# A change to a kernel

A Trainium2 kernel in raw Bass. Each change is traced through the code before it is run; then its result is given, and at the end why.

## The inputs

From the reference program:

~~~python
kernel_name = 'mk_flamingo_gated_d1_seqx_r4_3ad7b4'
~~~

The reference program's inputs, by name, type and shape:

~~~text
x: float32 [32, 100, 256]
ctx_1024: float32 [32, 361, 256]
mask_BxSxS2_bf1: bool [32, 100, 361]
g_xattn: float32 [1]
g_ffn: float32 [1]
L0_xattn_Wq: float32 [256, 256]
L0_xattn_bq: float32 [256]
L0_xattn_Wk: float32 [256, 256]
L0_xattn_bk: float32 [256]
L0_xattn_Wv: float32 [256, 256]
L0_xattn_bv: float32 [256]
L0_xattn_Wo: float32 [256, 256]
L0_xattn_bo: float32 [256]
L0_ffn_q_w: float32 [1024, 256]
L0_ffn_k_w: float32 [1024, 256]
L0_ffn_v_w: float32 [64, 256, 128]
L0_ffn_o_w: float32 [64, 128, 256]
L0_ffn_sel_v_w: float32 [64, 256]
L0_ffn_sel_o_w: float32 [64, 256]
L0_ffn_route_scale: float32 [1]
~~~

## The kernel

This version passes the check below. Parts that the changes do not touch are left out, as marked.

~~~python
from contextlib import ExitStack
import concourse.bass as bass
from concourse import mybir
F32 = mybir.dt.float32
F16 = mybir.dt.float16
U8 = mybir.dt.uint8
ALU = mybir.AluOpType
ACT = mybir.ActivationFunctionType
AX = mybir.AxisListType.X
NB, SQ, SK, D = 32, 100, 361, 256
T = NB * SQ
P = 128
NT = T // P
# ... lines 14 to 22 left out
H, E, PD = 8, 8, 128
HE = H * E
WS = 64.0
# ... lines 26 to 29 left out
def at_least(eng, sem, value):
    if not isinstance(value, int) or value > 0:
        eng.wait_ge(sem, value)
# ... lines 33 to 61 left out
class Store:
    def __init__(self, nc, ctx):
        self.nc, self.ctx = nc, ctx
    def sbuf(self, name, shape, dt=F32):
        return self.ctx.enter_context(self.nc.sbuf_tensor(name, shape, dt))
    def psum(self, name, shape):
        return self.ctx.enter_context(self.nc.psum_tensor(name, shape, F32))
    def sem(self, name):
        return self.ctx.enter_context(self.nc.semaphore(name))
    def sems(self, name, n):
        return [self.sem(f"{name}_{i}") for i in range(n)]
def rstd_steps(dve, mv, std, rstd, half, s_step, s_std, base):
# ... lines 74 to 77 left out
    dve.wait_ge(s_step, base + 2)
    dve.tensor_tensor(half[:, :], rstd[:, :], rstd[:, :], ALU.mult).then_inc(s_step, 1)
    dve.wait_ge(s_step, base + 3)
    dve.tensor_tensor(half[:, :], half[:, :], var, ALU.mult).then_inc(s_step, 1)
    dve.wait_ge(s_step, base + 4)
    dve.tensor_scalar(half[:, :], half[:, :], -0.5, 1.5, ALU.mult, ALU.add).then_inc(s_step, 1)
    dve.wait_ge(s_step, base + 5)
    dve.tensor_tensor(rstd[:, :], rstd[:, :], half[:, :], ALU.mult).then_inc(s_step, 1)
    dve.wait_ge(s_step, base + 6)
def stage_queries(nc, k, sems, cross, big, x, g_xattn, g_ffn, wq_t, bq, ctx_t, weights, biases, q_parts):
    with ExitStack() as ctx:
        m, held = Store(nc, ctx), Store(nc, sems)
        xt = big[:, 0:NT * D].rearrange("p (t d) -> p t d", d=D)
        xnt = m.sbuf("q_xnt", [P, DC, T])
        wq = m.sbuf("q_wq", [P, DC, D])
        bqc = m.sbuf("q_bq", [P, DC])
        st = m.sbuf("q_st", [P, NT, 6])
        mv = m.sbuf("q_mv", [P, NT, 2])
        std, rstd, half = (m.sbuf(n, [P, NT]) for n in ("q_std", "q_rstd", "q_half"))
        qhi = m.sbuf("q_hi", [P, DC, T], F16)
        qlo = m.sbuf("q_lo", [P, DC, T], F16)
        pt = m.psum("q_pt", [P, 2, 512])
        pq = m.psum("q_pq", [P, 4, 512])
        s_x = held.sems("q_s_x", 5)
# ... lines 102 to 108 stand in the diff
            held.sem(f"q_s_{n}") for n in ("xn", "t", "xnt", "q", "hi", "lo"))
        s_out = held.sems("q_s_out", 4)
        GROUPS, TILES = 5, NT // 5
        SHIFT = 4
        def tiles(g):
            return range(TILES * g, TILES * (g + 1))
# ... lines 115 to 138 stand in the diff
                sp.wait_ge(s_hi, DC * NC // 4 * (g + 1))
                sp.dma_start(q_parts[0, :, cut].rearrange("(c p) t -> p c t", p=P),
                             qhi[:, :, cut]).then_inc(s_out[g], 16)
                sp.wait_ge(s_lo, DC * NC // 4 * (g + 1))
                sp.dma_start(q_parts[1, :, cut].rearrange("(c p) t -> p c t", p=P),
                             qlo[:, :, cut]).then_inc(s_out[g], 16)
        def gpsimd(pool):
            pool.memset(k.ident[:, :], 0.0).then_inc(s_id, 1)
            pool.wait_ge(s_id, 1)
            pool.affine_select(out=k.ident[:, :], in_=k.ident[:, :], compare_op=ALU.not_equal,
                               fill=1.0, base=0, pattern=[[-1, P]],
                               channel_multiplier=1).then_inc(s_id, 1)
# ... lines 151 to 173 stand in the diff
                dve.wait_ge(s_x[g], 16)
                for t in tiles(g):
                    dve.bn_stats(st[:, t, :], xt[:, t, :]).then_inc(s_st, 1)
                dve.wait_ge(s_st, TILES * (g + 1))
                for t in tiles(g):
                    dve.bn_aggr(mv[:, t, :], st[:, t, :]).then_inc(s_mv, 1)
                dve.wait_ge(s_mv, TILES * (g + 1))
                rstd_steps(dve, mv[:, cut, :], std[:, cut], rstd[:, cut], half[:, cut], s_step, s_std, 6 * g)
                for t in tiles(g):
                    dve.tensor_scalar(xt[:, t, :], xt[:, t, :], mv[:, t, 0:1], rstd[:, t:t + 1],
                                      ALU.subtract, ALU.mult).then_inc(s_xn, 1)
            def low(n):
                c, w = n % DC, n // DC
                dve.wait_ge(s_hi, n + 1)
                dve.scalar_tensor_tensor(
                    out=qlo[:, c, w * NW:(w + 1) * NW], in0=pq[:, n % 4, 0:NW],
                    scalar=bqc[:, c:c + 1], in1=qhi[:, c, w * NW:(w + 1) * NW],
# ... lines 191 to 200 stand in the diff
            def root(g):
                cut = slice(TILES * g, TILES * (g + 1))
                act.wait_ge(s_step, 6 * g + 1)
                act.activation(std[:, cut], mv[:, cut, 1], ACT.Sqrt).then_inc(s_std, 1)
            root(0)
            act.wait_ge(s_w, 32)
            for g in range(GROUPS):
                for t in tiles(g):
                    act.wait_ge(s_t, t + 1)
# ... lines 210 to 218 stand in the diff
                    c, w = n % DC, n // DC
                    act.wait_ge(s_q, n + 1)
                    act.activation(qhi[:, c, w * NW:(w + 1) * NW], pq[:, n % 4, 0:NW],
                                   ACT.Identity, bias=bqc[:, c:c + 1]).then_inc(s_hi, 1)
                    between(n - SHIFT)
        def tensor(pe, between):
            pe.wait_ge(s_id, 2)
            for g in range(GROUPS):
                for t in tiles(g):
                    pe.wait_ge(s_xn, t + 1)
                    at_least(pe, s_xnt, t - 1)
                    for c in range(DC):
                        last = pe.transpose(pt[:, t % 2, c * P:(c + 1) * P],
                                            xt[:, t, c * P:(c + 1) * P], k.ident[:, :])
                    last.then_inc(s_t, 1)
                if g == 0:
                    pe.wait_ge(s_w, 32)
                pe.wait_ge(s_xnt, TILES * (g + 1))
                for n in units(g):
                    c, w = n % DC, n // DC
                    at_least(pe, s_lo, n - 3)
                    for kc in range(DC):
                        last = pe.matmul(pq[:, n % 4, 0:NW], wq[:, kc, c * P:(c + 1) * P],
                                         xnt[:, kc, w * NW:(w + 1) * NW],
# ... lines 243 to 248 left out
        programs.s_weights, programs.s_split, programs.s_tanh = s_cw, s_clo, s_tanh
        programs.s_zero, programs.s_stored = s_zero, s_out
        return programs
def stage_cross(nc, k, sems, queries, cross, x, ctx_t, mask, q_parts, k_parts, big, mv, x1):
# ... lines 253 to 256 left out
    def lagging(b, i, lag, work):
        if lag <= i < XH + lag:
            work(b, i - lag)
        elif i < lag and not is_first(b):
            work(b.before(), i - lag + XH)
    with ExitStack() as ctx:
        m, held = Store(nc, ctx), Store(nc, sems)
        wo, bkc, bvc, bor = cross.w[:, 2, :, :], cross.bkc, cross.bvc, cross.bor
        whi, wlo, ctxb, ctxh, ctxl = cross.whi, cross.wlo, cross.ctxb, cross.ctxh, cross.ctxl
        qst, vz, ex = cross.qst, cross.vz, cross.ex
        ones, bvb, tgbo, khi, klo = cross.ones, cross.bvb, cross.tgbo, cross.khi, cross.klo
        kst, mraw, mbias, xb, xbias = cross.kst, cross.mraw, cross.mbias, cross.xb, cross.xbias
# ... lines 269 to 282 left out
        s_one, s_bvb, s_bo, s_tg = (held.sem(f"c_s_{n}") for n in ("one", "bvb", "bo", "tg"))
        s_ctx, s_kwh, s_kwl, s_kst, s_qst, s_mask, s_x, s_st = (
            held.sems(f"c_s_{n}", 2) for n in ("ctx", "kwh", "kwl", "kst", "qst", "mask", "x", "st"))
        s_k, s_khi, s_klo, s_v, s_vz, s_mb, s_xb = (
            held.sem(f"c_s_{n}") for n in ("k", "khi", "klo", "v", "vz", "mb", "xb"))
        s_s, s_sm, s_ex, s_t, s_extd, s_exta, s_pv = (
            held.sem(f"c_s_{n}") for n in ("s", "sm", "ex", "tr", "extd", "exta", "pv"))
        s_pass_dve, s_pass_pool, s_pass_sp = (held.sem(f"c_s_pass_{n}") for n in ("dve", "pool", "sp"))
        s_bn, s_mv, s_kept = (held.sem(f"c_s_{n}") for n in ("bn", "mv", "kept"))
        s_ch, s_cl = held.sem("c_s_ch"), held.sem("c_s_cl")
        s_rd, s_rdx, s_r, s_rt, s_an, s_o, s_x1 = (
            held.sem(f"c_s_{n}") for n in ("rd", "rdx", "r", "rt", "an", "o", "x1"))
# ... lines 295 to 304 left out
        def sync_programs(sp):
            def load_ctx(b):
                at_least(sp, s_cl, b.n - 1)
                sp.dma_start(ctxb[:, b.par, :, :],
                             ctx_t[b.n, :, :].rearrange("(c p) s -> p c s", p=P)
# ... lines 310 to 324 left out
            def stack_keys(b):
                for part, done, src, landed in ((0, s_khi, khi, s_kwh), (1, s_klo, klo, s_kwl)):
                    sp.wait_ge(done, DC * (b.n + 1))
                    sp.dma_start(k_parts[b.par, part, :, :].rearrange("(c p) s -> p c s", p=P),
                                 src[:, b.par, :, :]).then_inc(landed[b.par], 16)
                at_least(sp, s_s, XH * (b.n - 1))
                for part, landed in enumerate((s_kwh, s_kwl)):
                    sp.wait_ge(landed[b.par], 16 * (b.half + 1))
# ... lines 333 to 341 left out
            def start(g):
# ... lines 343 to 348 left out
                elif g == 1:
                    sp.wait_ge(queries.s_zero, 1)
                    sp.wait_ge(queries.s_stored[0], 32)
                    load_queries(fixed(0))
                elif g == 2:
# ... lines 354 to 365 left out
            def rest():
                for g in range(4):
                    sp.wait_ge(queries.s_stored[g], 32)
# ... lines 369 to 373 left out
        def gpsimd(pool):
            def split(b):
# ... lines 376 to 378 left out
                pool.tensor_copy(ctxh[:, b.par, :, :], ctxb[:, b.par, :, :]).then_inc(s_ch, 1)
                pool.wait_ge(s_ch, b.n + 1)
                pool.tensor_tensor(ctxl[:, b.par, :, :], ctxb[:, b.par, :, :], ctxh[:, b.par, :, :],
                                   ALU.subtract).then_inc(s_cl, 1)
            pool.wait_ge(queries.s_split, 4)
            pool.sem_inc(s_ch, 2)
            pool.sem_inc(s_cl, 2)
            def widen_mask(b):
                pool.wait_ge(s_mask[b.par], 16 * (b.half + 1))
                at_least(pool, s_sm, XH * (b.n - 1))
                pass_wait(pool, s_pass_pool)
                pool.tensor_scalar(mbias[:, b.par, :], mraw[:, b.par, :], BIG, -BIG,
                                   ALU.mult, ALU.add).then_inc(s_mb, 1)
            def bias_x(b):
                pool.wait_ge(s_x[b.par], 16 * (b.half + 1))
                at_least(pool, s_x1, b.n - 1)
                pool.tensor_tensor(xbias[:, b.par, :], xb[:, b.par, :], tgbo[0:SQ, :],
                                   ALU.add).then_inc(s_xb, 1)
            def body(b):
                bias_x(b)
                if later(b, 1):
                    widen_mask(later(b, 1))
                if later(b, 3):
                    split(later(b, 3))
            widen_mask(fixed(0))
            split(fixed(2))
            pool.wait_ge(s_tg, 1)
            batches(pool, body)
        def vector_programs(dve):
# ... lines 408 to 414 stand in the diff
            def key_lo(b, c):
                dve.wait_ge(s_khi, DC * b.n + c + 1)
                at_least(dve, s_kwl[b.par], 16 * b.half)
                dve.scalar_tensor_tensor(out=klo[:, b.par, c, :], in0=p_p[:, c, 0:SK],
                                         scalar=bkc[:, c:c + 1], in1=khi[:, b.par, c, :],
                                         op0=ALU.add, op1=ALU.subtract).then_inc(s_klo, 1)
            def masked(b, h):
                if h == 0:
                    dve.wait_ge(s_mb, b.n + 1)
                dve.wait_ge(s_s, XH * b.n + h + 1)
                at_least(dve, s_ex, XH * b.n + h - 3)
                pass_wait(dve, s_pass_dve)
                dve.tensor_tensor_reduce(
                    out=sm[:, h % 4, :], in0=p_s[0:SQ, h % 2, 0:SK], in1=mbias[:, b.par, :],
                    scale=-0.25 / WS, scalar=BIG, op0=ALU.add, op1=ALU.min,
                    accum_out=nmax[:, h % 4:h % 4 + 1]).then_inc(s_sm, 1)
            def copy_ext(b, h):
                if h in ACT_COPIES:
                    return
                dve.wait_ge(s_t, XH * b.n + h + 1)
                at_least(dve, s_pv, XH * b.n + h + 1 - RING)
                dve.tensor_copy(ext[:, h % RING, :], p_t[0:KW, h % 2, 0:KC * SQ]).then_inc(s_extd, 1)
            def rden_spread(b):
                dve.wait_ge(s_ex, XH * (b.n + 1))
                dve.reciprocal(rden[:, :], den[:, b.par, :]).then_inc(s_rd, 1)
# ... lines 440 to 443 left out
            def normalize(b):
                dve.wait_ge(s_pv, XH * (b.n + 1))
                dve.wait_ge(s_rt, b.n + 1)
                at_least(dve, s_o, b.n)
                dve.tensor_tensor(an[:, :], p_a[:, b.par, 0:DC * SQ], rt[:, :], ALU.mult).then_inc(s_an, 1)
            def residual(b):
                dve.wait_ge(s_o, b.n + 1)
                dve.wait_ge(s_xb, b.n + 1)
                dve.scalar_tensor_tensor(out=x1b[:, b.n, :], in0=p_a[0:SQ, b.par, 0:D],
                                         scalar=k.tanh_g[0:SQ, 0:1], in1=xbias[:, b.par, :],
                                         op0=ALU.mult, op1=ALU.add).then_inc(s_x1, 1)
            def moments(b):
                dve.wait_ge(s_x1, b.n + 1)
                at_least(dve, s_mv, b.n)
                pass_wait(dve, s_pass_dve)
                dve.bn_stats(st[:, :], x1b[:, b.n, :]).then_inc(s_bn, 1)
            def mean_var(b):
                dve.wait_ge(s_bn, b.n + 1)
                at_least(dve, s_kept, b.n)
                pass_wait(dve, s_pass_dve)
                dve.bn_aggr(smv[:, :], st[:, :]).then_inc(s_mv, 1)
            def keep(b):
                dve.wait_ge(s_mv, b.n + 1)
                dve.tensor_copy(mv[0:SQ, b.n, :], smv[:, :]).then_inc(s_kept, 1)
            def start(n):
                if n in (0, 3):
                    for c in range(DC):
# ... lines 471 to 477 stand in the diff
                                      ALU.mult).then_inc(s_tg, 1)
            def body(b):
                for i in range(XH):
                    lagging(b, i, LAG_C, copy_ext)
                    masked(b, i)
                    if i == 15 and later(b, 2):
                        key_lo(later(b, 2), 0)
                    if i == 0 and not is_first(b) and later(b, 1):
                        key_lo(later(b, 1), 1)
                    if i == 2 and not is_first(b):
                        rden_spread(b.before())
                    if i == 7 and not is_first(b):
                        normalize(b.before())
                    if i == 11 and not is_first(b):
                        residual(b.before())
                    if i == 12 and not is_first(b):
                        moments(b.before())
                    if i == 13 and not is_first(b):
                        mean_var(b.before())
                    if i == 14 and not is_first(b):
                        keep(b.before())
            def rest():
                batches(dve, body)
                last = fixed(NB - 1)
# ... lines 502 to 510 left out
        def scalar_programs(act):
            def key_hi(b, c):
                act.wait_ge(s_k, DC * b.n + c + 1)
                at_least(act, s_kwh[b.par], 16 * b.half)
                act.activation(khi[:, b.par, c, :], p_p[:, c, 0:SK], ACT.Identity,
                               bias=bkc[:, c:c + 1]).then_inc(s_khi, 1)
            def values(b, c):
# ... lines 518 to 521 left out
                act.activation(vz[0:rows, b.par, c, :, 0:3:2, :],
                               p_p[0:rows, c % 2, 0:D].rearrange("p (j a d) -> p j a d", a=2, d=XD),
                               ACT.Copy, scale=1.0 / WS).then_inc(s_vz, 1)
# ... lines 525 to 536 left out
            def start(n):
# ... lines 538 to 540 left out
                elif n == 1:
                    act.wait_ge(queries.s_zero, 2)
                    values(fixed(0), 0)
                    values(fixed(0), 1)
                elif n == 2:
# ... lines 546 to 567 left out
            def rest():
                act.wait_ge(queries.s_zero, 3)
# ... lines 570 to 575 left out
        def tensor_programs(pe):
            def keys(b, c, kc):
# ... lines 578 to 581 left out
                for i, (w, x) in enumerate(((whi, ctxh), (whi, ctxl), (wlo, ctxh))):
# ... lines 583 to 587 left out
            def values(b, c, kc):
# ... lines 589 to 594 left out
                for i, (x, w) in enumerate(((ctxh, whi), (ctxh, wlo), (ctxl, whi))):
# ... lines 596 to 637 left out
            def turn_rden(b):
                pe.wait_ge(s_rdx, b.n + 1)
                for c in range(DC):
                    src = rdx[:, c * XG:(c + 1) * XG, :].rearrange("p h d -> p (h d)")
                    last = pe.transpose(p_a[:, b.par, RT + c * SQ:RT + (c + 1) * SQ], src,
                                        k.ident[0:SQ, 0:SQ])
                last.then_inc(s_r, 1)
            def project(b, c):
                if c == 0:
                    pe.wait_ge(s_an, b.n + 1)
                last = pe.matmul(p_a[0:SQ, b.par, 0:D], an[:, c * SQ:(c + 1) * SQ], wo[:, c, :],
                                 start=c == 0, stop=c == DC - 1)
                if c == DC - 1:
                    last.then_inc(s_o, 1)
            def project_all(b):
                for c in range(DC):
                    project(b, c)
            def start(n):
                if n in (0, 3):
                    for m in range(DC * DC):
                        keys(fixed(n // 3), m // DC, m % DC)
                elif n == 1:
                    for m in range(2 * DC):
                        values(fixed(0), m // DC, m % DC)
# ... lines 662 to 671 stand in the diff
                              stop=True).then_inc(s_bo, 1)
            ahead = {1: (1, values, 0, 0), 2: (1, values, 0, 1), 3: (1, values, 1, 0), 5: (1, values, 1, 1),
                     7: (1, values, 2, 0), 9: (1, values, 2, 1),
                     11: (2, keys, 0, 0), 13: (2, keys, 0, 1), 14: (2, keys, 1, 0), 15: (2, keys, 1, 1)}
            behind = {5: (turn_rden,), 10: (project_all,)}
            def body(b):
                for i in range(XH):
                    scores(b, i)
                    if i in ahead and later(b, ahead[i][0]):
                        n, work, *args = ahead[i]
                        work(later(b, n), *args)
                    if i in behind and not is_first(b):
                        work, *args = behind[i]
                        work(b.before(), *args)
                    lagging(b, i, LAG_T, turn)
                    lagging(b, i, LAG_A, attend)
            def rest():
                pe.wait_ge(s_tg, 1)
                batches(pe, body)
                last = fixed(NB - 1)
                for i in range(XH, XH + LAG_A):
                    lagging(last, i, LAG_T, turn)
                    lagging(last, i, LAG_A, attend)
                turn_rden(last)
# ... lines 696 to 704 left out
def stage_attention_in(nc, queries, cross):
    with nc.Block() as block:
        @block.sync
        def _(sp):
            start, rest = cross.sync(sp)
            queries.sync(sp, start)
            rest()
        @block.gpsimd
        def _(pool):
            queries.gpsimd(pool)
            cross.gpsimd(pool)
        @block.vector
        def _(dve):
            start, rest = cross.vector(dve)
            queries.vector(dve, start)
            rest()
        @block.scalar
        def _(act):
            start, rest = cross.scalar(act)
            queries.scalar(act, start)
            rest()
        @block.tensor
        def _(pe):
            start, rest = cross.tensor(pe)
            queries.tensor(pe, start)
            rest()
def stage_experts_in(nc, k, sems, big, mv, sel_t, q_t, k_t, v_t, rs, qk_out, v_out):
    with ExitStack() as ctx:
        m, held = Store(nc, ctx), Store(nc, sems)
# ... lines 734 to 742 left out
        m1, m2, top, tot = (m.sbuf(f"e_{n}", [P, NT * 2 * H]) for n in ("m1", "m2", "top", "tot"))
# ... lines 744 to 761 left out
        s_vst = held.sems("e_s_vst", 5)
        s_sel, s_rs, s_wq, s_wk = (held.sem(f"e_s_{n}") for n in ("sel", "rs", "wq", "wk"))
        s_vw, s_qo = held.sems("e_s_vw", 2), held.sems("e_s_qo", 2)
        s_ord, s_step, s_std, s_xnp = (held.sem(f"e_s_{n}") for n in ("ord", "step", "std", "xnp"))
        s_whi, s_wlo, s_xn, s_t, s_xhi, s_xlo, s_l, s_p, s_g = (
            held.sem(f"e_s_{n}") for n in ("whi", "wlo", "xn", "tr", "xhi", "xlo", "l", "p", "g"))
        s_qk, s_qe, s_vhi, s_vlo, s_vp = (held.sem(f"e_s_{n}") for n in ("qk", "qe", "vhi", "vlo", "vp"))
        s_pass, s_go = held.sem("e_s_pass"), held.sem("e_s_go")
        s_even, s_odd, s_av, s_ds, s_ts, s_ts1, s_vo = (
            held.sem(f"e_s_{n}") for n in ("even", "odd", "av", "ds", "ts", "ts1", "vo"))
        def normalize(eng, b):
            return eng.tensor_scalar(xn[:, b % 4, :], x1t[:, b, :], mv[0:SQ, b, 0:1], rstd[:, b:b + 1],
                                     ALU.subtract, ALU.mult)
        def logit_tiles(t, lag=0):
            old = lambda t: (t - 1) * SQ // P if 1 <= t < NB else NT if t >= NB else 0
# ... lines 777 to 780 left out
        NG = NT * 2 * H
# ... lines 782 to 811 left out
        def gpsimd(pool):
# ... lines 813 to 822 left out
            for h in range(H):
# ... lines 824 to 827 left out
                pool.dma_start(wst[:, h % 2, :, :],
                             v_t[:, h * E * PD:(h + 1) * E * PD].rearrange("(c p) n -> p c n", p=P)
                             ).then_inc(s_vw[h % 2], 16)
# ... lines 831 to 858 left out
        def vector(dve):
# ... lines 860 to 865 left out
            for t in range(NB):
# ... lines 867 to 871 left out
                if t == 1:
                    dve.wait_ge(s_whi, 1)
                    dve.scalar_tensor_tensor(out=slo[:, :, :], in0=sst[:, :, :], scalar=WS,
                                             in1=shi[:, :, :], op0=ALU.mult,
# ... lines 876 to 878 left out
            for w in range(2):
                dve.wait_ge(s_whi, 2 + w)
                dve.scalar_tensor_tensor(
                    out=qklo[:, :, w * H * PD:(w + 1) * H * PD], in0=wst[:, w, :, :], scalar=WS,
                    in1=qkhi[:, :, w * H * PD:(w + 1) * H * PD],
                    op0=ALU.mult, op1=ALU.subtract).then_inc(s_wlo, 1)
# ... lines 885 to 892 left out
            dve.wait_ge(s_p, NT)
# ... lines 894 to 896 left out
            step(dve.tensor_tensor(pick1, pick1, ranks, ALU.mult))
            step(dve.tensor_reduce(out=top[:, :], in_=pick1, axis=AX, op=ALU.max))
            step(dve.tensor_tensor(pick1, pick1, spread(top), ALU.is_equal))
            step(dve.scalar_tensor_tensor(out=pick2, in0=pick1, scalar=-3.0, in1=prob,
                                          op0=ALU.mult, op1=ALU.add))
            step(dve.tensor_reduce(out=m2[:, :], in_=pick2, axis=AX, op=ALU.max))
            step(dve.tensor_tensor(pick2, pick2, spread(m2), ALU.is_equal))
            step(dve.tensor_tensor(pick2, pick2, ranks, ALU.mult))
# ... lines 905 to 910 left out
            step(dve.tensor_scalar(tot[:, :], tot[:, :], rsb[:, 0:1], None, ALU.mult))
            step(dve.tensor_scalar(tot[:, :], tot[:, :], 1.0 / WS, None, ALU.mult))
            step(dve.tensor_tensor(m1[:, :], m1[:, :], tot[:, :], ALU.mult))
            step(dve.tensor_tensor(m2[:, :], m2[:, :], tot[:, :], ALU.mult))
            step(dve.tensor_tensor(pick1, pick1, spread(m1), ALU.mult))
            step(dve.tensor_tensor(pick2, pick2, spread(m2), ALU.mult))
            step(dve.tensor_tensor(pick1, pick1, pick2, ALU.add))
            for h in range(H):
                cut = slice(h % 2 * E * PD, (h % 2 + 1) * E * PD)
                vhi, vlo = (vhalf[:, h // 2, w, :, cut] for w in range(2))
                dve.wait_ge(s_vw[h % 2], 16 * (h // 2 + 1))
                dve.tensor_scalar(vhi, wst[:, h % 2, :, :], WS, None, ALU.mult).then_inc(s_vhi, 1)
                dve.wait_ge(s_vhi, h + 1)
                dve.scalar_tensor_tensor(out=vlo, in0=wst[:, h % 2, :, :], scalar=WS,
                                         in1=vhi, op0=ALU.mult, op1=ALU.subtract).then_inc(s_vlo, 1)
            go = k.gates[:, :].rearrange("p (t a n) -> p t a n", a=2, n=HE)[:, :, 1, :]
            dve.tensor_scalar(go, go, k.tanh_g[:, 1:2], None, ALU.mult).then_inc(s_go, 1)
            def unit(i, t, hh):
                n = 50 * i + 2 * t + hh
                for e in range(4):
                    gate = k.gates[:, bass.ds(t * P + 2 * E * i + E * hh + e, 1)]
                    chain = s_even if e % 2 == 0 else s_odd
                    if e < 2:
# ... lines 934 to 936 left out
                        dve.tensor_scalar(acc[:, hh, e, :], p_v[:, hh, 0, e * PD:(e + 1) * PD], gate,
                                          None, ALU.mult).then_inc(chain, 1)
                    else:
                        dve.wait_ge(chain, 2 * n + 1)
                        last = dve.scalar_tensor_tensor(
                            out=acc[:, hh, e % 2, :], in0=p_v[:, hh, 0, e * PD:(e + 1) * PD],
                            scalar=gate, in1=acc[:, hh, e % 2, :], op0=ALU.mult, op1=ALU.add)
# ... lines 944 to 949 left out
            with dve.Fori(0, H // 2 - 1) as i:
                with dve.Fori(0, NT) as t:
# ... lines 952 to 957 left out
        def scalar(act):
# ... lines 959 to 961 left out
            act.activation(shi[:, :, :], sst[:, :, :], ACT.Copy, scale=WS).then_inc(s_whi, 1)
            def probabilities(t):
                act.wait_ge(s_l, t + 1)
                act.activation(big[:, t * P:(t + 1) * P], p_q[:, t % QF, 0:P], ACT.Sigmoid,
                               scale=1.0 / WS).then_inc(s_p, 1)
            for t in range(NB):
# ... lines 968 to 972 left out
                if t >= NB // 2 and t % 2 == 0:
# ... lines 974 to 976 left out
                    last = act.activation(qkhi[:, :, w * H * PD:(w + 1) * H * PD][:, :, cut],
                                          wst[:, w, :, cut], ACT.Copy, scale=WS)
                    if part == PARTS - 1:
                        last.then_inc(s_whi, 1)
# ... lines 981 to 999 left out
            with act.Fori(0, H // 2 - 1) as i:
                with act.Fori(0, NT) as t:
# ... lines 1002 to 1007 left out
        def tensor(pe):
            def logits(t):
# ... lines 1010 to 1014 left out
                for n, (c, a, b) in enumerate((c, a, b) for c in range(DC)
# ... lines 1016 to 1033 left out
            pe.wait_ge(s_p, NT)
            for part in range(2):
                pe.wait_ge(s_wlo, 2 + part)
                with pe.Fori(part * H, (part + 1) * H) as u:
                    for w in range(NC):
                        pe.wait_ge(s_qe, NC * u + w + 1)
                        tok = slice(w * NW, (w + 1) * NW)
                        for n, (c, a, b) in enumerate((c, a, b) for c in range(DC)
# ... lines 1042 to 1047 left out
            def unit(i, t, hh):
                n = 50 * i + 2 * t + hh
                for half in range(2):
# ... lines 1051 to 1055 left out
                    for j, (c, a, w) in enumerate((c, a, w) for c in range(DC)
# ... lines 1057 to 1061 left out
            with pe.Fori(0, H // 2 - 1) as i:
                with pe.Fori(0, NT) as t:
# ... lines 1064 to 1073 left out
        programs.s_gated_dve, programs.s_gated_act = s_ds, s_av
        return programs
def stage_attention_out(nc, k, sems, experts, x1, qk, v, o_w, y):
    SCALE = PD ** -0.5 / WS ** 2
# ... lines 1078 to 1098 left out
    def first_head(eng, group, last_pair, piece=lambda h, buf, jj: None):
# ... lines 1100 to 1104 left out
        last_pair(NT - 1)
    def heads(eng, group, tile, piece, rest, end=lambda x: None):
        def turns(h, buf, more, jj):
            for u in range(2):
# ... lines 1109 to 1114 left out
                else:
                    for p, x in enumerate(tiles):
# ... lines 1117 to 1135 left out
    with ExitStack() as ctx:
        m, held = Store(nc, ctx), Store(nc, sems)
# ... lines 1138 to 1143 left out
        chi, clo = (m.sbuf(f"a_c{n}", [P, 2 * T], F16) for n in ("hi", "lo"))
        whi, wlo = (m.sbuf(f"o_w{n}", [P, 2, E * D], F16) for n in ("hi", "lo"))
        main = m.sbuf("o_main", [P, NT, D])
        side = m.sbuf("o_side", [P, NT, D])
# ... lines 1148 to 1150 left out
        s_q, s_k, s_v = (held.sems(f"a_s_{n}", 2) for n in ("q", "k", "v"))
        s_s, s_mx, s_mxs, s_ex, s_rs, s_n, s_t, s_ext, s_c, s_hi, s_lo = (
            held.sem(f"a_s_{n}") for n in ("s", "mx", "mxs", "ex", "rs", "n", "t", "ext", "c", "hi", "lo"))
        s_x, s_y, s_w, s_whi, s_wlo = (held.sem(f"o_s_{n}") for n in ("x", "y", "w", "whi", "wlo"))
        s_g = experts.s_gates
        s_p, s_av, s_main, s_side, s_pool, s_end = (
            held.sem(f"o_s_{n}") for n in ("p", "av", "main", "side", "pool", "end"))
        s_pass_pool, s_pass_sp = (held.sem(f"o_s_pass_{n}") for n in ("pool", "sp"))
        s_clear = held.sem("o_s_clear")
# ... lines 1160 to 1167 left out
        def load_piece(sp, h, jj):
            sp.dma_start(wst[:, bass.ds(jj * PIECE, PIECE)],
                         o_w[:, bass.ds(h * E * D + jj * PIECE, PIECE)]).then_inc(s_w, 16)
# ... lines 1171 to 1181 left out
        def sync(sp, store_values):
# ... lines 1183 to 1192 left out
            def weights(h, jj):
# ... lines 1194 to 1211 left out
            for g in range(5):
                sp.wait_ge(experts.s_values_stored[g], 16 * (1 + H // 2))
            with sp.Fori(1, H - 1) as h:
                with sp.Fori(0, NGR // 2) as jj:
                    groups(h, jj)
                    weights(h, jj)
            with sp.Fori(0, NGR // 2 - 1) as jj:
                groups(H - 1, jj)
                weights(H - 1, jj)
            groups(H - 1, NGR // 2 - 1, last=True)
            weights(H - 1, NGR // 2 - 1)
            cuts = (0, 5, 10, 15, 20, NT - 1, NT)
# ... lines 1224 to 1228 left out
        def gpsimd(pool, last_pair):
            def normalize(b):
                pool.wait_ge(s_rs, b.n + 1)
                rows = ex[:, b.par, :].rearrange("p (i s) -> p i s", i=GB)
                pool.tensor_tensor(rows, rows, rsum[:, b.par, :].unsqueeze(2).broadcast_to([SQ, GB, SQ]),
                                   ALU.mult).then_inc(s_n, 1)
# ... lines 1235 to 1244 left out
            def group(b, tiles):
                for i, one in enumerate(tiles):
# ... lines 1247 to 1257 left out
            pool.memset(side[:, CLEARED:NT, :], 0.0).then_inc(s_pool, POOL_AHEAD)
            heads(pool, group, tile, lambda h, buf, jj: None, lambda: None)
        def vector(dve, last_pair):
            dve.sem_inc(s_side, DVE_AHEAD)
            def maxima(b):
# ... lines 1263 to 1267 left out
                dve.tensor_scalar(mxs[:, b.par, :], mx[:, b.par, :], -SCALE, None,
                                  ALU.mult).then_inc(s_mxs, 1)
# ... lines 1270 to 1277 left out
            def low(b, col):
                dve.wait_ge(s_hi, b.n + 1)
                dve.tensor_tensor(clo[:, col], p_c[:, 0:GC], chi[:, col],
                                  ALU.subtract).then_inc(s_lo, 1)
            def tile(h, buf, x):
                dve.wait_ge(s_pool, 2 * (x.act + len(ACT_PAIRS[x.place])))
                for r, q in enumerate(DVE_PAIRS[x.place]):
                    n = x.dve + r
                    dve.wait_ge(s_p, 4 * NT * h + 4 * x.t + q + 1)
                    for j, (into, chain, ahead) in enumerate(((main, s_main, 0),
# ... lines 1288 to 1291 left out
                        dve.scalar_tensor_tensor(
                            out=into[:, x.t, :], in0=p_y[:, q, j, :], scalar=gate,
                            in1=into[:, x.t, :], op0=ALU.mult, op1=ALU.add).then_inc(chain, 1)
# ... lines 1295 to 1305 left out
            def piece(h, buf, jj):
                dve.wait_ge(s_whi, PIECES * h + jj + 1)
                cut = bass.ds(jj * PIECE, PIECE)
                dve.scalar_tensor_tensor(out=wlo[:, buf, cut], in0=wst[:, cut], scalar=WS,
                                         in1=whi[:, buf, cut], op0=ALU.mult,
# ... lines 1311 to 1325 left out
        def scalar(act, last_pair):
# ... lines 1327 to 1337 left out
            def high(b, col):
                act.wait_ge(s_c, b.n + 1)
                act.activation(chi[:, col], p_c[:, 0:GC], ACT.Copy).then_inc(s_hi, 1)
            def tile(h, buf, x):
                for r, q in enumerate(ACT_PAIRS[x.place]):
                    act.wait_ge(s_p, 4 * NT * h + 4 * x.t + q + 1)
# ... lines 1344 to 1358 left out
            def piece(h, buf, jj):
                act.wait_ge(s_w, 16 * (PIECES if isinstance(h, int) and h == 0 else PIECES * h + jj + 1))
                cut = bass.ds(jj * PIECE, PIECE)
                act.activation(whi[:, buf, cut], wst[:, cut], ACT.Copy, scale=WS).then_inc(s_whi, 1)
# ... lines 1363 to 1368 left out
        def tensor(pe, last_pair):
            def scores(b):
                pe.wait_ge(s_q[b.par], 16 * (b.half + 1))
                pe.wait_ge(s_k[b.par], 16 * (b.half + 1))
                at_least(pe, s_ex, b.n - 1)
                for i in range(GB):
                    cut = slice(i * SQ, (i + 1) * SQ)
                    last = pe.matmul(p_s[0:SQ, b.par, cut], qb[:, b.par, cut], kb[:, b.par, cut],
                                     start=True, stop=True)
                last.then_inc(s_s, 1)
            def turn(b):
                pe.wait_ge(s_n, b.n + 1)
                at_least(pe, s_ext, b.n)
                for i in range(GB):
                    cut = slice(i * SQ, (i + 1) * SQ)
                    last = pe.transpose(p_t[0:SQ, cut], ex[:, b.par, cut], k.ident[0:SQ, 0:SQ])
                last.then_inc(s_t, 1)
            def attend(b):
                pe.wait_ge(s_v[b.par], 16 * (b.half + 1))
                pe.wait_ge(s_ext, b.n + 1)
                at_least(pe, s_lo, b.n)
                for i in range(GB):
                    cut = slice(i * SQ, (i + 1) * SQ)
                    last = pe.matmul(p_c[:, cut], vb[:, b.par, i, :], ext[:, cut], start=True, stop=True)
# ... lines 1393 to 1398 stand in the diff
                    pe.wait_ge(s_lo, NGR * h + NGR)
                before = TT - 1 if x.place == 0 or x.last else x.place - 1
                for q in range(4):
                    if q in ACT_PAIRS[before]:
                        left = len(ACT_PAIRS[before]) - 1 - ACT_PAIRS[before].index(q)
                        pe.wait_ge(s_av, 2 * (ACT_AHEAD + x.act - left))
                    else:
                        left = len(DVE_PAIRS[before]) - 1 - DVE_PAIRS[before].index(q)
                        pe.wait_ge(s_side, DVE_AHEAD + x.dve - left)
                    cut = slice(2 * D * q, 2 * D * (q + 1))
                    for j, (a, b) in enumerate(((chi, whi), (chi, wlo), (clo, whi))):
                        last = pe.matmul(p_y[:, q, :, :].rearrange("p j d -> p (j d)"),
                                         a[:, bass.ds(buf * T + x.t * P, P)], b[:, buf, cut],
                                         start=j == 0, stop=j == 2)
                    last.then_inc(s_p, 1)
            def group(b, tiles):
                scores(b)
                if not is_first(b):
                    turn(b.before())
                if tiles:
                    tiles[0]()
                if not is_first(b):
                    attend(b.before())
                for one in tiles[1:]:
                    one()
            def rest():
                b = fixed(NB * H // GB - 1)
# ... lines 1426 to 1433 stand in the diff
        programs.vector, programs.scalar, programs.tensor = vector, scalar, tensor
        return programs
def stage_experts(nc, e, o):
    with nc.Block() as block:
        @block.sync
        def _(sp):
            e.sync(sp)
            o.sync_first(sp)
            o.sync(sp, e.sync_values(sp))
        @block.gpsimd
        def _(pool):
            o.gpsimd(pool, e.gpsimd(pool))
        @block.vector
        def _(dve):
            o.vector(dve, e.vector(dve))
        @block.scalar
        def _(act):
            o.scalar(act, e.scalar(act))
        @block.tensor
        def _(pe):
            o.tensor(pe, e.tensor(pe))
class Constants:
    pass
def constants(nc, ctx):
    k = Constants()
# ... lines 1459 to 1461 left out
    k.gates = m.sbuf("gates", [P, NT * 2 * HE])
    return k
def cross_inputs(nc, ctx):
# ... lines 1465 to 1467 left out
    c.bkc, c.bvc = m.sbuf("c_bk", [P, DC]), m.sbuf("c_bv", [P, DC])
    c.bor = m.sbuf("c_bo", [1, D])
    c.whi, c.wlo = (m.sbuf(f"c_w{n}", [P, 2, DC, D], F16) for n in ("hi", "lo"))
    c.ctxb = m.sbuf("c_ctx", [P, 2, DC, SK])
# ... lines 1472 to 1481 left out
def flamingo(nc, x, ctx_t, mask, g_xattn, g_ffn, wq, bq, wk, bk, wv, bv, wo, bo, sel, qw, kw, vw, ow, rs, y):
# ... lines 1483 to 1489 left out
    with ExitStack() as ctx, ExitStack() as sems:
        k = constants(nc, ctx)
        with ExitStack() as inner:
# ... lines 1493 to 1495 left out
            with ExitStack() as innermost, ExitStack() as sems:
                c = cross_inputs(nc, innermost)
                queries = stage_queries(nc, k, sems, c, big, x, g_xattn, g_ffn, wq, bq, ctx_t, (wk, wv, wo), (bk, bv, bo), q_parts)
                cross = stage_cross(nc, k, sems, queries, c, x, ctx_t, mask, q_parts, k_parts, big, mv, x1)
                stage_attention_in(nc, queries, cross)
# ... lines 1501 to 1503 left out
def kernel(**inputs):
# ... lines 1505 to 1514 left out
    arrays = {
        "x": np.ascontiguousarray(arr("x").reshape(T, D)),
        "ctx_t": np.ascontiguousarray(arr("ctx_1024").transpose(0, 2, 1)),
# ... lines 1518 to 1520 left out
        "wq": turned("L0_xattn_Wq"), "bq": column("L0_xattn_bq"),
        "wk": turned("L0_xattn_Wk"), "bk": column("L0_xattn_bk"),
        "wv": turned("L0_xattn_Wv"), "bv": column("L0_xattn_bv"),
        "wo": turned("L0_xattn_Wo"), "bo": arr("L0_xattn_bo"),
# ... lines 1525 to 1539 left out
~~~

## The check

Each version is built for the chip and then run in the instruction-level simulator with its race detector on. The run must end, and the outputs must be finite and agree with the reference within bounds. A version can fail by a data race, a semaphore race, a deadlock, NaN or inf, wrong values, a read of memory that it has not written, or a refusal by the build. The simulator fills memory that was never written with NaN and refuses most reads of bytes that still belong to an earlier tile. The race detector takes semaphore waits and drains, with what follows from them, as order. Queue order serves between TensorE's matmuls and transposes, except in the row-tile case below; on another engine it does not order a compute instruction's write after an earlier compute instruction's read, whatever the distance. It also counts as data races, when nothing orders them, two engines on one PSUM bank and 32-partition quadrant, reads included; two matmuls from different row tiles of one tiling mode into one bank and quadrant; and two Pool instructions in which different Q7 cores both read or both write the same 16 partitions, the cores being counted from each operand's start partition. A wait on an engine's compute instruction covers its earlier compute instructions. Most reads of SBUF or PSUM bytes last written under another tensor's name are refused, padding included.

## Change 1, to the kernel above

~~~diff
--- before.py
+++ after.py
@@ -102,7 +102,8 @@
         s_w = held.sem("q_s_w")
         s_id = held.sem("q_s_id")
         s_cw, s_cx = held.sem("q_s_cw"), held.sems("q_s_cx", 2)
-        s_zero, s_chi, s_clo = (held.sem(f"q_s_{n}") for n in ("zero", "chi", "clo"))
+        s_kw, s_vw = held.sem("q_s_kw"), held.sem("q_s_vw")
+        s_zero, s_whi, s_chi, s_clo = (held.sem(f"q_s_{n}") for n in ("zero", "whi", "chi", "clo"))
         s_g, s_tanh = held.sem("q_s_g"), held.sem("q_s_tanh")
         s_st, s_mv, s_step, s_std = (held.sem(f"q_s_{n}") for n in ("st", "mv", "step", "std"))
         s_xn, s_t, s_xnt, s_q, s_hi, s_lo = (
@@ -115,24 +116,34 @@
         def units(g):
             return range(*(TILES * n * P // NW * DC for n in (g, g + 1)))
         def sync(sp, between):
-            for i in range(GROUPS):
+            bk, bv, bo = biases
+            def load_x(i):
                 sp.dma_start(xt[:, TILES * i:TILES * (i + 1), :],
                              x[TILES * P * i:TILES * P * (i + 1), :].rearrange("(t p) d -> p t d", p=P)
                              ).then_inc(s_x[i], 16)
-                if i == 1:
-                    sp.dma_start(wq[:, :, :], wq_t.rearrange("(c p) e -> p c e", p=P)).then_inc(s_w, 16)
-                    sp.dma_start(bqc[:, :], bq).then_inc(s_w, 16)
+            def load_weight(i, landed):
+                sp.dma_start(cross.w[:, i, :, :], weights[i].rearrange("(c p) e -> p c e", p=P)
+                             ).then_inc(landed, 16)
+            def load_context(b):
+                sp.dma_start(cross.ctxb[:, b, :, :], ctx_t[b, :, :].rearrange("(c p) s -> p c s", p=P)
+                             ).then_inc(s_cx[b], 16)
+            load_x(0)
+            sp.dma_start(wq[:, :, :], wq_t.rearrange("(c p) e -> p c e", p=P)).then_inc(s_w, 16)
+            sp.dma_start(bqc[:, :], bq).then_inc(s_w, 16)
+            load_weight(0, s_kw)
+            sp.dma_start(cross.bkc[:, :], bk).then_inc(s_kw, 16)
+            load_x(1)
+            load_context(0)
+            load_weight(1, s_vw)
+            load_x(2)
+            load_context(1)
+            load_x(3)
+            load_x(4)
             for i, g in enumerate((g_xattn, g_ffn)):
                 sp.dma_start(k.tanh_g[:, i:i + 1], g.partition_broadcast(P)).then_inc(s_g, 16)
-            for i, w in enumerate(weights):
-                sp.dma_start(cross.w[:, i, :, :], w.rearrange("(c p) e -> p c e", p=P)).then_inc(s_cw, 16)
-            bk, bv, bo = biases
-            sp.dma_start(cross.bkc[:, :], bk).then_inc(s_cw, 16)
+            load_weight(2, s_cw)
             sp.dma_start(cross.bvc[:, :], bv).then_inc(s_cw, 16)
             sp.dma_start(cross.bor[:, :], bo.rearrange("(a n) -> a n", a=1)).then_inc(s_cw, 16)
-            for b in range(2):
-                sp.dma_start(cross.ctxb[:, b, :, :], ctx_t[b, :, :].rearrange("(c p) s -> p c s", p=P)
-                             ).then_inc(s_cx[b], 16)
             for g in range(4):
                 between(g)
                 cut = slice(g * T // 4, (g + 1) * T // 4)
@@ -151,23 +162,28 @@
             pool.memset(cross.qst[:, :, :, :], 0.0).then_inc(s_zero, 1)
             pool.memset(cross.vz[:, :, :, :, :, :], 0.0).then_inc(s_zero, 1)
             pool.memset(cross.ex[:, :, :], 0.0).then_inc(s_zero, 1)
-            pool.wait_ge(s_cw, 96)
-            pool.tensor_scalar(cross.bkc[:, :], cross.bkc[:, :], WS, None, ALU.mult).then_inc(s_zero, 1)
-            for i in range(2):
+            def split_weight(i):
                 pool.tensor_scalar(cross.whi[:, i, :, :], cross.w[:, i, :, :], WS, None,
-                                   ALU.mult).then_inc(s_chi, 1)
-                pool.wait_ge(s_chi, 2 * i + 1)
+                                   ALU.mult).then_inc(s_whi, 1)
+                pool.wait_ge(s_whi, 2 * i + 1)
                 pool.tensor_scalar(cross.w[:, i, :, :], cross.w[:, i, :, :], WS, None,
-                                   ALU.mult).then_inc(s_chi, 1)
-                pool.wait_ge(s_chi, 2 * i + 2)
+                                   ALU.mult).then_inc(s_whi, 1)
+                pool.wait_ge(s_whi, 2 * i + 2)
                 pool.tensor_tensor(cross.wlo[:, i, :, :], cross.w[:, i, :, :], cross.whi[:, i, :, :],
                                    ALU.subtract).then_inc(s_clo, 1)
-            for b in range(2):
+            def split_context(b):
                 pool.wait_ge(s_cx[b], 16)
                 pool.tensor_copy(cross.ctxh[:, b, :, :], cross.ctxb[:, b, :, :]).then_inc(s_chi, 1)
-                pool.wait_ge(s_chi, 5 + b)
+                pool.wait_ge(s_chi, b + 1)
                 pool.tensor_tensor(cross.ctxl[:, b, :, :], cross.ctxb[:, b, :, :],
                                    cross.ctxh[:, b, :, :], ALU.subtract).then_inc(s_clo, 1)
+            pool.wait_ge(s_kw, 32)
+            pool.tensor_scalar(cross.bkc[:, :], cross.bkc[:, :], WS, None, ALU.mult).then_inc(s_zero, 1)
+            split_weight(0)
+            split_context(0)
+            pool.wait_ge(s_vw, 16)
+            split_weight(1)
+            split_context(1)
         def vector(dve, between):
             def normalize_group(g):
                 cut = slice(TILES * g, TILES * (g + 1))
@@ -191,10 +207,11 @@
                     op0=ALU.add, op1=ALU.subtract).then_inc(s_lo, 1)
                 between(n - SHIFT)
             normalize_group(0)
+            normalize_group(1)
             dve.wait_ge(s_w, 32)
             for g in range(GROUPS):
-                if g < GROUPS - 1:
-                    normalize_group(g + 1)
+                if g < GROUPS - 2:
+                    normalize_group(g + 2)
                 for n in units(g):
                     low(n)
         def scalar(act, between):
@@ -210,9 +227,11 @@
                     act.activation(xnt[:, :, t * P:(t + 1) * P],
                                    pt[:, t % 2, 0:DC * P].rearrange("p (c n) -> p c n", c=DC),
                                    ACT.Copy).then_inc(s_xnt, 1)
-                if g < GROUPS - 1:
-                    root(g + 1)
-                else:
+                if g == 0:
+                    root(1)
+                if g < GROUPS - 2:
+                    root(g + 2)
+                if g == GROUPS - 1:
                     act.wait_ge(s_g, 32)
                     act.activation(k.tanh_g[:, :], k.tanh_g[:, :], ACT.Tanh).then_inc(s_tanh, 1)
                 for n in units(g):
@@ -408,7 +427,7 @@
             def bias_values():
                 dve.memset(ones[:, :], 1.0).then_inc(s_one, 1)
                 dve.wait_ge(s_one, 1)
-                dve.wait_ge(queries.s_weights, 96)
+                dve.wait_ge(queries.s_weights, 48)
                 for c in range(DC):
                     dve.tensor_scalar(bvb[:, c, :], ones[:, :], bvc[:, c:c + 1], None,
                                       ALU.mult).then_inc(s_bvb, 1)
@@ -471,7 +490,7 @@
                         key_lo(fixed(n // 3), c)
                 elif n == 4:
                     bias_values()
-                elif n == 6:
+                elif n == 8:
                     dve.wait_ge(s_bo, 1)
                     dve.wait_ge(queries.s_tanh, 1)
                     dve.tensor_scalar(tgbo[:, :], p_p[:, 0, 0:D], k.tanh_g[:, 0:1], None,
@@ -662,10 +681,10 @@
                 elif n == 2:
                     for m in range(DC):
                         values(fixed(0), 2, m)
-                elif n == 5:
+                elif n == 7:
                     pe.wait_ge(s_bvb, DC)
                     pe.wait_ge(s_klo, 2 * DC)
-                    pe.wait_ge(queries.s_weights, 96)
+                    pe.wait_ge(queries.s_weights, 48)
                     for c in range(DC):
                         pe.matmul(p_p[:, 0, 0:D], bvb[:, c, :], wo[:, c, :], start=c == 0, stop=False)
                     pe.matmul(p_p[:, 0, 0:D], ones[0:1, :], bor[:, :], start=False,
@@ -1393,6 +1412,8 @@
                 last.then_inc(s_c, 1)
             def tile(h, buf, x):
                 if x.place == 0:
+                    pe.wait_ge(experts.s_gated_dve, 2 + NT * H)
+                    pe.wait_ge(experts.s_gated_act, 8 + 4 * NT * H)
                     pe.wait_ge(s_wlo, PIECES * (h + 1))
                     pe.wait_ge(s_lo, NGR * h + NGR - 1)
                 if not x.last and x.place == TT - 1:
@@ -1426,8 +1447,6 @@
                 turn(b)
                 attend(b)
             first_head(pe, group, last_pair)
-            pe.wait_ge(experts.s_gated_dve, 2 + NT * H)
-            pe.wait_ge(experts.s_gated_act, 8 + 4 * NT * H)
             heads(pe, group, tile, lambda h, buf, jj: None, rest)
         programs = Programs()
         programs.sync_first, programs.sync, programs.gpsimd = sync_first, sync, gpsimd
~~~

### Trace

1. Hunks in order.
 - Semaphores: adds `s_kw`, `s_vw`, `s_whi`.
 - SP: reorders loads of `xt`, `wq`, `cross.w`, `bkc`, `ctxb`; `s_cw` now counts three DMAs.
 - Pool: interleaves weight and context splits over `whi`, `w`, `wlo`, `ctxh`, `ctxl`; counters `s_whi`, `s_chi`, `s_clo`.
 - DVE: normalizes two groups ahead.
 - ACT: `root` two groups ahead.
 - Cross stage: 96 becomes 48 in two places; the `bo` product moves from start 5 to 7 on TensorE, its reader from 6 to 8 on DVE (`p_p` bank 0).
 - Output stage: two PE waits move from before `heads` into `tile`, under `x.place == 0`.

2. DMA counts. `s_kw` gets `cross.w[:, 0]` and `bkc`: 32, and Pool waits 32, the full sum. `s_vw` gets `cross.w[:, 1]`: 16, waited 16. `s_cw` gets `cross.w[:, 2]`, `bvc`, `bor`: 48. `s_w` still gets 32 and each `s_x[i]` and `s_cx[b]` gets 16. The Trainium skill's DMA bandwidth page warns that an intermediate value says nothing about which bytes have landed. Every wait here is on the full total. All six bias and weight loads still occur once, and `bk, bv, bo = biases` now precedes its uses.

3. Does any reader use a tensor its new semaphore no longer covers? `bias_values` reads `bvc`: in the 48. The `bo` product reads `wo` (`cross.w[:, 2]`) and `bor`: in the 48. `bkc` is read by `key_hi` and `key_lo` after Pool scales it in place, signalled as the fourth `s_zero`; that signal is unchanged. What orders ACT's read after it lies partly in omitted lines. No printed wait for 96 remains.

4. Pool counters by hand. `split_weight(0)`: `s_whi` 1, wait 1, in-place scale gives 2, wait 2, subtract gives `s_clo` 1. `split_context(0)`: `s_chi` 1, wait `b + 1` = 1, `s_clo` 2. `split_weight(1)`: `s_whi` 3, wait 3, then 4, wait 4, `s_clo` 3. `split_context(1)`: `s_chi` 2, wait 2, `s_clo` 4. The overwrite of `w` follows the reader through the first wait, and the subtraction follows the overwrite through the second. Same-engine read after write is therefore fenced each time. All operands are SBUF and start at partition 0, so Pool core assignment agrees.

5. `s_clo` is exported as `s_split`. Does its changed meaning hurt? Formerly 1, 2, 3, 4 meant w0, w1, c0, c1; now w0, c0, w1, c1. The values 1, 3 and 4 cover the same set as before. Only a lone wait for 2 meaning w1 would weaken. The printed user is `pool.wait_ge(queries.s_split, 4)` before `sem_inc(s_ch, 2)` and `sem_inc(s_cl, 2)`, which covers everything. PE's waits inside `keys` and `values` are not printed.

6. Can `ctxb` be overwritten early? `load_ctx` holds on `s_cl`, at least 1 for batch 2, and that is only raised after `s_split` 4. Closed.

7. Unit numbering. `NW` is omitted. The store wait `DC * NC // 4 * (g + 1)` with cuts of 800 tokens fits NW = 400, NC = 8, giving 16 units: 0-1, 2-5, 6-7, 8-11, 12-15. DVE's `between(n - SHIFT)` then runs from -4 to 11, so starts 7 and 8 exist.

8. Does the deeper lookahead block? DVE now runs `normalize_group(1)` before any `low`; it needs `s_std` from `root(1)`. ACT does `root(0)`, waits `s_w`, and copies tiles 0-4. Those need `s_t` from PE, which needs `s_xn` 1-5, raised by `normalize_group(0)`. Then `root(1)` waits `s_step` 7, raised in group 1's chain. `root(2)` waits 13, and DVE enters `normalize_group(2)` at g = 0 before `low(0)`. It depends on no `low`, so both proceed.

9. Middle and last trips. g = 1: DVE finishes `low(0)`, `low(1)`, which need `s_hi` 2 from ACT's g = 0, then `normalize_group(3)`. ACT copies tiles 5-9, transposed by PE after units 0-1, then `root(3)` at 19. g = 2: `normalize_group(4)` needs `root(4)` at 25, which follows copies 10-14. PE reaches those after units 2-5, whose largest requirement is `s_lo` 2, and after starts 0 and 1; start 0's DVE side runs after `low(4)`, before g = 2. No cycle. g = 3 and 4 have no normalization on DVE and no `root` on ACT. Roots are issued 0 to 4 in order, matching `base` 6g, and the `cut` slices are disjoint.

10. The moved `bo` product. If PE lags by SHIFT too (its call is omitted), start 7 follows unit 11. It waits `s_bvb` 2, from DVE start 4 after `low(8)`, and `s_klo` 4, from start 3 after `low(7)`. `low(8)` needs only `s_hi` 9, from unit 8. DVE start 8 follows `low(12)` and waits `s_bo` and `s_tanh`; ACT runs Tanh before unit 12's activation, so `s_tanh` is already up.

11. Is `p_p` bank 0 reused between PE start 7 and DVE start 8? PE's printed starts use keys at 0 and 3, values at 1 and 2, and then the product. The main loop is held by `pe.wait_ge(s_tg, 1)`. The earlier DVE read is covered by `s_klo`, and ACT's key reads by the `s_khi` wait inside `key_lo`. The bank is free of conflict.

12. The moved PE waits protect `p_y` banks against reads of the experts' `p_v`. `p_y` is written only in `tile`. Is the first tile of a head always place 0? The same branch holds `pe.wait_ge(s_wlo, PIECES * (h + 1))`, which each head's first matmul with `wlo` needs, so place 0 comes first. The new waits precede every `p_y` matmul. Their constants 202 and 808 are unchanged; inside the loops they repeat on counters already reached.

13. Does work ahead of that tile lose protection? In `group`, `scores` and `turn` come before `tiles[0]()`, and `attend` after it. `scores` and `turn` write `p_s` and `p_t`, which `first_head` already wrote without the wait. The first `attend` in `heads`, which could let ACT write `chi`, still follows the waits if that group carries a tile; the tile lists are omitted. The waited increments come from DVE and ACT streams that run `last_pair` in their own `first_head`, so moving the wait later adds no dependency.

14. Semaphores grow by three, with distinct names; the query stage holds about 32. No SBUF is added.

15. Weighing. No certain fault appears. The riskiest access is the first `p_y` matmul over the experts' banks, closed by the waits under `x.place == 0`. Next is the changed meaning of `s_split`, closed in print by the wait for 4. Residual doubt lies in omitted waits and buffer overlaps. The forecast is that the version should pass.

Verdict before the run: it passes the check (chance of passing: 86 in 100).

### Result

The version passed the check.

## Why change 1 passed

A near version deadlocked:

~~~text
DeadlockException: Deadlock detected!
simulate(): machine quiescent with 53 timeline(s) still parked — deadlock:
  core 0 I-1990: parked on SemWait { wait: SyncWait { sync_type: semaphore, id: 155, ant_name: Some("c_s_v"), wait_mode: sem_ge_imm, wait_value: Some(1), wait_reg: None }, receive_overhead_ns: 8 }
  core 0 I-2909: parked on SemWait { wait: SyncWait { sync_type: semaphore, id: 154, ant_name: Some("c_s_klo"), wait_mode: sem_ge_imm, wait_value: Some(1), wait_reg: None }, receive_overhead_ns: 29 }
[cut]
~~~

From that version to this one:

~~~diff
--- before.py
+++ after.py
@@ -228,7 +228,9 @@
                                    pt[:, t % 2, 0:DC * P].rearrange("p (c n) -> p c n", c=DC),
                                    ACT.Copy).then_inc(s_xnt, 1)
-                if g < GROUPS - 1:
-                    root(g + 1)
-                else:
+                if g == 0:
+                    root(1)
+                if g < GROUPS - 2:
+                    root(g + 2)
+                if g == GROUPS - 1:
                     act.wait_ge(s_g, 32)
                     act.activation(k.tanh_g[:, :], k.tanh_g[:, :], ACT.Tanh).then_inc(s_tanh, 1)
~~~

The place most easily broken is the two-group lookahead on DVE. Two code facts decide it: each queue runs in order, and `root(g)` must be reachable before anything that waits on DVE work queued behind `normalize_group(g)`.

Units per group are 0-1, 2-5, 6-7, 8-11, 12-15. In group 1, DVE runs `normalize_group(3)`, which needs `root(3)`, before `low(2)` to `low(5)`. Cross start 0 on DVE, with `key_lo`, follows `low(4)`.

In the near version ACT issues `root(g + 1)`, so `root(3)` comes in group 2, after units 2-5 and the interleaved starts 0 and 1. ACT start 1 reads PE's values and parks on `c_s_v` at 1 (likely I-1990). PE's values wait for `c_s_klo` at 1 (likely I-2909, as the bank of `p_p` is reused). That increment belongs to `key_lo`, behind `normalize_group(3)`. The message names the semaphores but not the engines, and the waits in `values` are left out.

Here `root(g + 2)` precedes `units(g)`: `root(3)` is issued in group 1 before unit 2, and `root(4)` in group 2 before unit 6. `root(1)` at `g == 0` fills the remaining gap, so DVE always reaches `key_lo`. Chip behaviour is not run.

The trace in hindsight. The forecast was right. Steps 8 and 9 decided it: they place `root(3)` in ACT's group 1 at `s_step` 19 and DVE's start 0 after `low(4)`, before `normalize_group(4)`, which is the edge the near version lacks. Step 9 did not name the `c_s_v` and `c_s_klo` waits, and step 15 ranked the `p_y` banks as the greater risk although the run points to the root order. Steps 3, 5, 10, 11, 12 and 13 rested partly on left-out lines: PE's waits inside `keys` and `values`, PE's SHIFT, ACT's later starts, the place-0 order and the bank sharing, and the tile lists. The pass settles these for the checker.

To carry over. When one engine's lookahead is deepened, check that the partner engine issues its matching step before any interleaved work that waits, even through a third engine, on what the first engine has queued behind that lookahead.
